# A vision transformer block: patch tokens, causal attention, top-1 routed expert MLP

A Trainium2 kernel in raw Bass, and a series of changes to it. Each change is traced through the code, then its result is given.

The kernel turns a batch of two images into 512 tokens in four tiles of 128, then runs layer norms, causal attention and a feed-forward layer in which one expert is chosen per token. The list `ORDER` names stages such as `tok`, `qkv`, `scores` and `y`, and the compute engines walk it, each doing its own part of a stage. Matmul results go to two three-bank PSUM tensors `big` and two one-bank tensors `small`, whose successive uses are numbered by `BIG` and `SMALL`. Engines are ordered only by explicit semaphores: `small_full` and `big_full` announce results, and `read_by` gives the count that must be reached before the Tensor engine reuses a bank. High and low parts of operands are split into `fp32r` tensors so that matmuls keep more precision.

## The inputs

The reference program's inputs, by name, type and shape:

~~~text
x: float32 [2, 3, 64, 64]
L0_tok_ln_gamma: float32 [144]
L0_tok_ln_beta: float32 [144]
L0_tok_W: float32 [144, 192]
L0_tok_b: float32 [192]
L0_attn_W_attn: float32 [192, 576]
L0_attn_b_attn: float32 [576]
L0_attn_W_proj: float32 [192, 192]
L0_attn_b_proj: float32 [192]
L0_ffn_router_w: float32 [192, 4]
L0_ffn_router_b: float32 [4]
L0_ffn_w1: float32 [4, 192, 192]
L0_ffn_b1: float32 [4, 192]
L0_ffn_w2: float32 [4, 192, 192]
L0_ffn_b2: float32 [4, 192]
~~~

## The kernel

This version passes the check below. Parts that the changes do not touch are left out, as marked.

~~~python
import concourse.bass as bass
from concourse import mybir
from contextlib import ExitStack
def vit_tower(nc, x, tok_gamma, tok_beta, tok_w, tok_b, w_attn, b_attn, w_proj, b_proj,
              router_w, router_b, w1, b1, w2, b2, out):
    fp32 = mybir.dt.float32
    fp32r = mybir.dt.float32r
    bf16 = mybir.dt.bfloat16
    ALU = mybir.AluOpType
    ACT = mybir.ActivationFunctionType
    AX = mybir.AxisListType
    P = 128
    B, C, IMG, _ = x.shape
    PATCH = 4
    SHIFT = PATCH // 2
    G = IMG // PATCH
    ROWS = C * PATCH
    KINDS = 3
    FK = ROWS * PATCH
    F = KINDS * FK
    FB = F - P
    D = tok_w.shape[1]
    DB = D - P
    S = G * G
    TPB = S // P
    NT = B * TPB
    TOK = B * S
    H = 12
    HS = D // H
    HG = 4
    NG = H // HG
    UNITS = B * NG
    PAIRS = H // 2
    SLOT = 4 * HS
    NE, HID = router_w.shape[1], w1.shape[2]
    NH = NE * HID
    HC = NH // P
    TOK_EPS = 1e-5
    EPS = 1e-5
    SCALE = float(HS) ** -0.5
    MASKED = -1e30
    START = (36,)
    FILL = {"tok_t": (0, 2, 0, 0), "tok": (0, 13, 0, 0), "x2_t": (0, 2)}
    STEADY = {("max_t", 0): (("pv", 0), 4),
              ("qkv", 3): (("pv", 0), 4), ("scores", 2): (("pv", 0), 4)}
    OFF = float(2 ** 30)
    ctx = ExitStack()
    with ctx:
        def sb(name, shape, dt=fp32):
            return ctx.enter_context(nc.sbuf_tensor(name, shape, dt))
        def sem(name):
            return ctx.enter_context(nc.semaphore(name))
# ... lines 53 to 55 left out
        patches = sb("patches", [B * G, G, F])
        tokens = sb("tokens", [P, NT, F])
        tokw_a = sb("tokw_a", [P, D])
        tokw_b = sb("tokw_b", [FB + 1, D])
# ... lines 60 to 75 left out
        projw = sb("projw", [P, NG, TPB, D])
        projb = sb("projb", [P, D])
        w2_sb = sb("w2_sb", [P, HC, D])
        b2_sb = sb("b2_sb", [NE, D])
# ... lines 80 to 93 left out
        first_wins = sb("first_wins", [P, TPB, NE])
        stats = sb("stats", [P, NT, 6])
        mv = sb("mv", [P, NT, 2])
        var_eps = sb("var_eps", [P, NT])
        rstd = sb("rstd", [P, NT])
        xn = sb("xn", [P, NT, D])
        xs = sb("xs", [P, NT, 2, D], fp32r)
        xt = sb("xt", [P, 3, TOK], fp32r)
        ft_a = sb("ft_a", [P, TOK])
        ft_b = sb("ft_b", [FB + 1, TOK])
        h = sb("h", [P, NT, D])
        halves = sb("halves", [P, 2, 2 * H, 4, HS], fp32r)
        qk_t = sb("qk_t", [P, NG, 4, TOK], fp32r)
        v_aug = sb("v_aug", [P, NT, 2 * H + 1, HS])
        neg_max = sb("neg_max", [P, 2, TPB, HG])
        max_parts = sb("max_parts", [P, 2, TPB, 2, HG], bf16)
        max_t = sb("max_t", [2 * HG, 2, S], bf16)
        probs = sb("probs", [P, 2, HG * (S + P)])
        recip = sb("recip", [P, 2, P])
        ctx_t = sb("ctx_t", [P, B, NG, P])
        best = sb("best", [P, NT])
        tie = sb("tie", [P, NT, NE])
        onehot = sb("onehot", [P, NT, NE])
        onehot_t = sb("onehot_t", [NE, TOK], fp32r)
        others_t = sb("others_t", [NE + 2, TOK], fp32r)
        hidden = sb("hidden", [P, B, HC, S])
        skip = sb("skip", [P, NT, D])
        result = sb("result", [P, NT, D])
        big = [ctx.enter_context(nc.psum_tensor(f"big{i}", [P, 3 * 512], fp32)) for i in range(2)]
        small = [ctx.enter_context(nc.psum_tensor(f"small{i}", [P, 512], fp32)) for i in range(2)]
        ORDER = []
        ORDER += [(stage, int(n)) for stage, n in (use.split() for use in (
            "tok_t 0, tok_t 1, tok 0, tok 1, split 0, x2_t 0, x2_t 1, tok_t 2, tok_t 3, qkv 0, tok 2, tok 3, low 0, xn 1, qkv 1, v 0, low 1,"
            "v 1, turn 0, turn 1, split 1,"
            "scores 0, x2_t 2, x2_t 3, qkv 2, low 2, v 2, max_t 0, weights 0, scores 1, expo 0, qkv 3, low 3, v 3, max_t 1, turn 2, scores 2, turn 3, pv 0, max_t 2, expo 1,"
            "scores 3, expo 2, pv 1, max_t 3, scores 4, expo 3, pv 2, max_t 4, scores 5, expo 4,"
            "proj 0, pv 3, max_t 5, expo 5, norm 0, split 2, pv 4, x3_t 0, pv 5, route 0, hidden 0, proj 1, more 0,"
            "onehot_t 0, more 1, mask 0, norm 1, split 3, y 0, x3_t 1, y 1, route 1, hidden 1, onehot_t 1,"
            "more 2, more 3, mask 1, y 2, y 3").split(","))]
        BIG = [use for use in ORDER if use[0] in ("qkv", "turn", "scores", "expo", "x3_t", "hidden")]
        def small_bank(use):
            if use[0] in ("tok_t", "tok", "x2_t", "y"):
                return use[1] % 2
            return int(use[0] == "pv" and use[1] < UNITS - 1 or use in (("route", 0), ("onehot_t", 0)))
        SMALL = [[use for use in ORDER if use not in BIG and use[0] not in ("v", "low", "xn", "split", "weights", "norm", "more", "mask") and small_bank(use) == w]
                 for w in range(2)]
        def big_use(what):
            n = BIG.index(what)
            return n % 2, n // 2
        def small_use(what):
            w = 0 if what in SMALL[0] else 1
            return w, SMALL[w].index(what)
        img_in, up_in, zero_in = sem("img_in"), sem("up_in"), sem("zero_in")
        first_in = sem("first_in")
        pad_done = sem("pad_done")
        patches_done = sem("patches_done")
        tokens_in = [sem(f"tokens_in{t}") for t in range(NT)]
        tokw_in, qkvw_in, projw_in, rw_in = sem("tokw_in"), sem("qkvw_in"), sem("projw_in"), sem("rw_in")
        projb_in, h_biased = sem("projb_in"), sem("h_biased")
        w1_in, w2_in = sem("w1_in"), sem("w2_in")
        gb_in = sem("gb_in")
        consts = sem("consts")
        idents = sem("idents")
        ones_set = sem("ones_set")
        ftb_full, ftb_done = sem("ftb_full"), sem("ftb_done")
        stats_done, aggr_done = sem("stats_done"), sem("aggr_done")
        dve_step = sem("dve_step")
        pool_step = sem("pool_step")
        var_done = sem("var_done")
# ... lines 163 to 189 left out
        small_full = [sem(f"small_full{i}") for i in range(2)]
        h_in, h_out, logit_in, max_done = sem("h_in"), sem("h_out"), sem("logit_in"), sem("max_done")
        warm_set, recip_done, proj_zero = sem("warm_set"), sem("recip_done"), sem("proj_zero")
        block = ctx.enter_context(nc.Block())
        def cols(t):
            return slice(P * t, P * t + P)
        def regroup(queue, t):
            i0 = B * (G // TPB) * (t % TPB) + t // TPB
            queue.dma_start(tokens[:, t, :],
                            patches[i0:i0 + B * (G // TPB) - 1:B, :, :]).then_inc(tokens_in[t], 16)
        def load_chunks(queue, dst, rows, done, blocks=1):
            for c, p0, r0, r1 in ((0, 0, 0, P), (1, 0, P, D), (1, DB, 0, DB), (2, 0, DB, D)):
                d = dst[p0:p0 + r1 - r0, c, :]
                if blocks > 1:
                    d = d.rearrange("d (e n) -> d e n", e=blocks)
                queue.dma_start(d, rows(slice(r0, r1))).then_inc(done, 16)
        @block.sync
        def _(sp):
            x_rows = x.rearrange("b c (i r) w -> b i c (r w)", r=PATCH)
            for b in range(B):
                sp.dma_start(img[b:B * G:B, :, :].rearrange("i (c r) w -> i c (r w)", c=C),
                             x_rows[b]).then_inc(img_in, 16)
            sp.dma_start(first_up[:, :, SHIFT:PATCH, :], x[:, :, 0:SHIFT, :]).then_inc(first_in, 16)
            planes = tok_w.rearrange("(q c) n -> c q n", c=F // 16)
            sp.dma_start(tokw_a[:], planes[0:P // 16]).then_inc(tokw_in, 16)
            sp.dma_start(tokw_b[0:FB, :], planes[P // 16:]).then_inc(tokw_in, 16)
            sp.wait_ge(patches_done, 4)
            for t in (0, 2):
                regroup(sp, t)
            sp.dma_start(tokw_b[FB:FB + 1, :], tok_b.rearrange("(a n) -> a n", a=1)).then_inc(tokw_in, 16)
            load_chunks(sp, qkvw, lambda r: w_attn[r], qkvw_in)
            sp.wait_ge(bias_split, 1)
            for i in range(2):
                sp.dma_start(qkv_bias[i:i + 1, :].bitcast(fp32), bias_parts[:, i, 0:NB1].bitcast(fp32)).then_inc(bias_rows, 16)
                sp.dma_start(r_bias[i:i + 1, :].bitcast(fp32), bias_parts[0:NE, i, NB1 + NB2:].bitcast(fp32)).then_inc(bias_rows, 16)
            sp.dma_start(projb[:], b_proj.rearrange("(a n) -> a n", a=1).to_broadcast([P, D])).then_inc(projb_in, 16)
            sp.wait_ge(proj_zero, 1)
            heads = w_proj.rearrange("(g j d) n -> j d g n", g=NG, j=HG)
            for j in range(HG):
                for i in range(TPB):
                    p0 = HS * (TPB * j + i)
                    sp.dma_start(projw[p0:p0 + HS, :, i, :], heads[j]).then_inc(projw_in, 16)
            load_chunks(sp, rw, lambda r: router_w[r], rw_in)
            w1_v = w1.rearrange("e d n -> d e n")
            load_chunks(sp, w1_sb, lambda r: w1_v[r], w1_in, NE)
            sp.dma_start(w2_sb[:], w2.rearrange("e n d -> (e n) d").rearrange("(c p) d -> p c d", p=P))\
                .then_inc(w2_in, 16)
            sp.dma_start(b2_sb[:], b2).then_inc(w2_in, 16)
            sp.wait_ge(hid_set, 1)
            for i in range(2):
                sp.dma_start(hid_rows[NE + i:NE + i + 1, :].bitcast(fp32),
                             bias_parts[:, i, NB1:NB1 + NB2].bitcast(fp32)).then_inc(hid_b1, 16)
            for t in range(NT):
                sp.wait_ge(result_done, t + 1)
                sp.dma_start(out[t // TPB, cols(t % TPB), :], result[:, t, :]).then_inc(out_done, 16)
            sp.wait_ge(out_done, 16 * NT)
        @block.gpsimd
        def _(pool):
            step = [0]
            def link(ins):
                step[0] += 1
                ins.then_inc(pool_step, 1)
                pool.wait_ge(pool_step, step[0])
# ... lines 253 to 263 left out
            pool.wait_ge(bias_zero, 1)
            with nc.allow_non_contiguous_dma(reason="small vectors"):
                pool.dma_start(bias_in[:, 0:NB1], b_attn.rearrange("(p c) -> p c", c=NB1)).then_inc(bias_loaded, 16)
                pool.dma_start(bias_in[:, NB1:NB1 + NB2],
# ... lines 268 to 280 left out
            def rstds(b):
                n_rstd[0] += 1
                pool.wait_ge(var_done, n_rstd[0])
                s = slice(TPB * b, TPB * b + TPB)
                nc.gpsimd.tensor_tensor(rstd[:, s], var_eps[:, s], minus_half[:], ALU.pow).then_inc(rstd_done, 1)
            def causal(u):
                pool.wait_ge(exp_done, u + 1)
                on = probs[:, u % 2, 0:HG * S].rearrange("p (g q) -> p g q", g=HG)[:, :, 0:P]
                off = probs[:, u % 2, HG * S:].rearrange("p (g q) -> p g q", g=HG)
                for blk in (on, off):
                    nc.gpsimd.affine_select(out=blk, in_=blk, compare_op=ALU.is_ge, fill=0.0, base=0,
                                            pattern=[[0, HG], [1, P]], channel_multiplier=-1)\
                        .then_inc(causal_done, 1)
            def skips(b):
                pool.wait_ge(xn_done, 2 * NT + TPB * b + TPB)
                s = slice(TPB * b, TPB * b + TPB)
                nc.gpsimd.tensor_tensor(skip[:, s, :], h[:, s, :], xn[:, s, 0:D], ALU.add)\
                    .then_inc(skip_done, 1)
            def low_halves(lo, w, hi, c):
                return nc.gpsimd.tensor_tensor(lo[:, c, :], w[:, c, :], hi[:, c, :].bitcast(fp32), ALU.subtract)
            rstds(0)
            rstds(1)
            for stage, n in ORDER:
# ... lines 304 to 317 left out
                if stage == "weights":
                    pool.wait_ge(projb_in, 16)
                    for b in range(B):
                        pool.wait_ge(xn_done, NT + TPB * b + TPB)
                        s = slice(TPB * b, TPB * b + TPB)
                        nc.gpsimd.tensor_tensor(h[:, s, :], h[:, s, :], projb[:].unsqueeze(1).to_broadcast([P, TPB, D]),
# ... lines 324 to 334 left out
        def _(act):
            def affine_in(n, vec):
                planes = vec.rearrange("(q c a) -> c q a", c=F // 16, a=1)
                with nc.allow_non_contiguous_dma(reason="a small vector"):
                    act.dma_start(gb_a[:, n:n + 1], planes[0:P // 16]).then_inc(gb_in, 16)
                    act.dma_start(gb_b[0:FB, n:n + 1], planes[P // 16:]).then_inc(gb_in, 16)
            for b in range(B):
                rows = x[b, :, SHIFT:IMG - SHIFT, :].rearrange("c (i r) w -> i c (r w)", r=PATCH)
                act.dma_start(img_up[B + b:B * G:B, :, :].rearrange("i (c r) w -> i c (r w)", c=C),
                              rows).then_inc(up_in, 16)
            affine_in(0, tok_gamma)
            act.wait_ge(patches_done, 4)
            regroup(act, 1)
            affine_in(1, tok_beta)
            act.wait_ge(warm_set, 1)
            nc.scalar.activation(first_act[:], warm[:, 0:1], ACT.Identity)
            def small_in(what):
                w, n = small_use(what)
                act.wait_ge(small_full[w], n + 1)
                return w
            def tok_turned(t):
                w = small_in(("tok_t", t))
                nc.scalar.activation(ft_a[:, cols(t)], small[w][:, 0:P], ACT.Identity, bias=gb_a[:, 1:2],
                                     scale=gb_a[:, 0:1]).then_inc(ft_done, 1)
            def turned_copy(t):
                w = small_in(("x2_t", t))
                nc.scalar.activation(xt[:, :, cols(t)], small[w][:, 0:3 * P].rearrange("p (c q) -> p c q", c=3),
                                     ACT.Copy).then_inc(x2t_done, 1)
            def x_high(n):
                for t in range(TPB * (n % B), TPB * (n % B) + TPB):
                    act.wait_ge(xn_done, NT * (1 + n // B) + t + 1)
                    nc.scalar.activation(xs[:, t, 0, :], xn[:, t, :], ACT.Copy).then_inc(xhi_done, 1)
            def split_high(t):
                a, n = big_use(("qkv", t))
                act.wait_ge(qk_full, t + 1)
                if t >= 2:
                    a2, n2 = big_use(("turn", t - 2))
                    act.wait_ge(big_full[a2], n2 + 1)
                q = big[a][:, 0:D].rearrange("p (n d) -> p n d", n=H)
                k = big[a][:, D:2 * D].rearrange("p (n d) -> p n d", n=H)
                nc.scalar.activation(halves[:, t % 2, 0:H, 0:2, :], q.unsqueeze(2).to_broadcast([P, H, 2, HS]),
                                     ACT.Copy).then_inc(hi_done, 1)
                nc.scalar.activation(halves[:, t % 2, H:2 * H, 0:4:2, :],
                                     k.unsqueeze(2).to_broadcast([P, H, 2, HS]), ACT.Copy).then_inc(hi_done, 1)
            def values_in(t):
                a, n = big_use(("qkv", t))
                act.wait_ge(big_full[a], n + 1)
                v = big[a][:, 512:512 + D].rearrange("p (n d) -> p n d", n=H)
                nc.scalar.activation(v_aug[:, t, 1:2 * H:2, :], v, ACT.Copy).then_inc(v_done, 1)
            def turned_halves(t):
                a, m = big_use(("turn", t))
                for g in (0, 2):
                    if g == 0:
                        act.wait_ge(turn_full, 2 * t + 1)
                    else:
                        act.wait_ge(big_full[a], m + 1)
                    nc.scalar.activation(qk_t[:, g, :, cols(t)],
                                         big[a][:, 512 * g:512 * g + 512].rearrange("p (n q) -> p n q", n=4),
                                         ACT.Copy).then_inc(turned[g], 1)
            def max_rows(u):
                w = small_in(("max_t", u))
                if u >= 2:
                    a, n = big_use(("expo", u - 2))
                    act.wait_ge(big_full[a], n + 1)
                src = small[w][0:2 * HG, 0:P].bitcast(bf16)
                nc.scalar.activation(max_t[:, u % 2, :], src, ACT.Copy).then_inc(maxt_done, 1)
            def exps(u):
                a, n = big_use(("expo", u))
                act.wait_ge(big_full[a], n + 1)
                if u >= 2:
                    w, m = small_use(("pv", u - 2))
                    act.wait_ge(small_full[w], m + 1)
                nc.scalar.activation(probs[:, u % 2, :], big[a][:, :], ACT.Exp, scale=SCALE).then_inc(exp_done, 1)
            def gelu(b):
                a, _ = big_use(("hidden", b))
                for c in range(0, HC, 2):
                    act.wait_ge(hidden_full, (HC * b + c) // 2 + 1)
                    nc.scalar.activation(hidden[:, b, c:c + 2, :],
                                         big[a][:, S * c:S * (c + 2)].rearrange("p (c q) -> p c q", c=2),
                                         ACT.Gelu).then_inc(hidden_done, 1)
            def qkvw_high(c):
                nc.scalar.activation(qkvw_hi[:, c, :], qkvw[:, c, :], ACT.Copy).then_inc(qkvw_hi_done, 1)
            act.wait_ge(gb_in, 16 * 4)
            act.wait_ge(ones_set, 2)
            for stage, n in ORDER:
                if stage == "tok_t":
                    tok_turned(n)
                if (stage, n) == ("tok_t", 1):
                    act.wait_ge(qkvw_in, 16 * 4)
                    qkvw_high(0)
                    qkvw_high(1)
                if stage == "weights":
                    act.wait_ge(rw_in, 16 * 4)
                    nc.scalar.activation(rw_hi[:], rw[:], ACT.Copy).then_inc(weights_hi, 1)
                    act.wait_ge(w2_in, 16 * 2)
                    nc.scalar.activation(b2_hi[:], b2_sb[:], ACT.Copy).then_inc(weights_hi, 1)
                    act.wait_ge(w1_in, 16 * 4)
                    for c in range(3):
                        nc.scalar.activation(w1_hi[:, c, :], w1_sb[:, c, :], ACT.Copy).then_inc(weights_hi, 1)
                if stage == "split":
                    x_high(n)
                if (stage, n) == ("split", 0):
                    qkvw_high(2)
                if stage == "tok" and n >= TPB:
                    w = small_in(("tok", n))
                    act.wait_ge(stats_done, NT + n + 1)
                    nc.scalar.activation(h[:, n, :], small[w][:, 0:D], ACT.Copy).then_inc(h_in, 1)
                if stage == "x2_t":
                    turned_copy(n)
                if stage == "qkv":
                    split_high(n)
                if stage == "v":
                    values_in(n)
                if stage == "turn":
                    turned_halves(n)
                if stage == "max_t":
                    max_rows(n)
                if stage == "expo":
                    exps(n)
                if stage == "x3_t":
                    a, m = big_use(("x3_t", n))
                    act.wait_ge(big_full[a], m + 1)
                    for i in range(TPB):
                        nc.scalar.activation(xt[:, :, cols(TPB * n + i)],
                                             big[a][:, 512 * i:512 * i + 3 * P].rearrange("p (c q) -> p c q", c=3),
                                             ACT.Copy).then_inc(x3t_done, 1)
                if stage == "mask":
                    gelu(n)
        @block.vector
        def _(dve):
            step = [0]
            def link(ins):
                step[0] += 1
                ins.then_inc(dve_step, 1)
                dve.wait_ge(dve_step, step[0])
            def small_in(what):
                w, n = small_use(what)
                dve.wait_ge(small_full[w], n + 1)
                return w
            def big_in(what):
                a, n = big_use(what)
                dve.wait_ge(big_full[a], n + 1)
                return a
# ... lines 478 to 483 left out
            def patch_view(k, j0=0):
                return patches[:, j0:G, FK * k:FK * k + FK].rearrange("p j (r c) -> p j r c", c=PATCH)
# ... lines 486 to 500 left out
            def variances(b, eps):
                ts = range(TPB * b, TPB * b + TPB)
                stats_of[0] += TPB
                dve.wait_ge(stats_done, stats_of[0])
                for t in ts:
                    nc.vector.bn_aggr(mv[:, t, :], stats[:, t, :]).then_inc(aggr_done, 1)
                dve.wait_ge(aggr_done, stats_of[0])
                nc.vector.tensor_scalar(var_eps[:, ts[0]:ts[-1] + 1], mv[:, ts[0]:ts[-1] + 1, 1], eps, None,
                                        ALU.add).then_inc(var_done, 1)
            def normalise(src, b, width):
                n_rstd[0] += 1
                dve.wait_ge(rstd_done, n_rstd[0])
                for t in range(TPB * b, TPB * b + TPB):
                    nc.vector.tensor_scalar(xn[:, t, 0:width], src[:, t, :], mv[:, t, 0:1], rstd[:, t:t + 1],
                                            ALU.subtract, ALU.mult).then_inc(xn_done, 1)
            def split_low(t):
                a, _ = big_use(("qkv", t))
                dve.wait_ge(hi_done, 2 * t + 2)
                q = big[a][:, 0:D].rearrange("p (n d) -> p n d", n=H)
                k = big[a][:, D:2 * D].rearrange("p (n d) -> p n d", n=H)
                wide = [P, H, 2, HS]
                for x_, rows, slots in ((q, slice(0, H), slice(2, 4)), (k, slice(H, 2 * H), slice(1, 4, 2))):
                    nc.vector.tensor_tensor(
                        halves[:, t % 2, rows, slots, :], x_.unsqueeze(2).to_broadcast(wide),
                        halves[:, t % 2, rows, 0, :].bitcast(fp32).unsqueeze(2).to_broadcast(wide),
                        ALU.subtract).then_inc(lo_done, 1)
            def turned_halves(t):
                a, _ = big_use(("turn", t))
                dve.wait_ge(turn_full, 2 * t + 2)
                nc.vector.tensor_copy(qk_t[:, 1, :, cols(t)],
                                      big[a][:, 512:2 * 512].rearrange("p (n q) -> p n q", n=4)).then_inc(turned[1], 1)
# ... lines 532 to 547 left out
            def context(u):
                w = small_in(("pv", u))
                nc.vector.reciprocal(recip[:, u % 2, :], small[w][:, P:2 * P]).then_inc(recip_done, 1)
                dve.wait_ge(recip_done, u + 1)
                nc.vector.tensor_tensor(ctx_t[:, u // NG, u % NG, :], small[w][:, 0:P], recip[:, u % 2, :],
                                        ALU.mult).then_inc(pv_out, 1)
            def attention_out(b):
                w = small_in(("proj", b))
                dve.wait_ge(h_biased, b + 1)
                s = slice(TPB * b, TPB * b + TPB)
                nc.vector.tensor_tensor(h[:, s, :], small[w][:, 0:TPB * D].rearrange("p (t d) -> p t d", t=TPB),
                                        h[:, s, :], ALU.add).then_inc(h_out, 1)
                dve.wait_ge(h_out, b + 1)
                for t in (TPB * b, TPB * b + 1):
                    nc.vector.bn_stats(stats[:, t, :], h[:, t, :]).then_inc(stats_done, 1)
            def route(b):
                w = small_in(("route", b))
                s = slice(TPB * b, TPB * b + TPB)
                logit = small[w][:, 0:TPB * NE].rearrange("p (t e) -> p t e", t=TPB)
                top = best[:, s].unsqueeze(2).to_broadcast([P, TPB, NE])
                link(nc.vector.tensor_reduce(best[:, s], logit, AX.X, ALU.max))
                nc.vector.tensor_tensor(tie[:, s, :], logit, top, ALU.is_equal).then_inc(logit_in, 1)
                dve.wait_ge(logit_in, b + 1)
                link(nc.vector.tensor_tensor(tie[:, s, :], tie[:, s, :], first_wins[:], ALU.mult))
                link(nc.vector.tensor_reduce(best[:, s], tie[:, s, :], AX.X, ALU.max))
                nc.vector.tensor_tensor(onehot[:, s, :], tie[:, s, :], top, ALU.is_equal)\
                    .then_inc(onehot_done, 1)
            def onehot_rows(b):
                w = small_in(("onehot_t", b))
                s = slice(S * b, S * b + S)
                dve.wait_ge(others_set, 1)
                nc.vector.tensor_scalar(others_t[0:NE, s], small[w][0:NE, 0:S], 1.0, None,
                                        ALU.subtract).then_inc(onehott_done, 1)
                nc.vector.tensor_copy(onehot_t[:, s], small[w][0:NE, 0:S]).then_inc(onehott_done, 1)
            def last_sum(t):
                w = small_in(("y", t))
                dve.wait_ge(skip_done, t // TPB + 1)
                nc.vector.tensor_tensor(result[:, t, :], small[w][:, 0:D], skip[:, t, :],
                                        ALU.add).then_inc(result_done, 1)
            nc.vector.memset(v_aug[:, :, 0:2 * H + 1:2, :], 0.0).then_inc(ones_set, 1)
# ... lines 588 to 590 left out
            nc.vector.tensor_tensor(bias_parts[:, 1, :], bias_in[:], bias_parts[:, 0, :].bitcast(fp32),
                                    ALU.subtract).then_inc(bias_split, 1)
            nc.vector.memset(ones_r[:].bitcast(fp32), 1.0).then_inc(ones_set, 1)
            def tok_turned(t):
                dve.wait_ge(gb_in, 16 * 4)
                dve.wait_ge(ones_set, 1)
                dve.wait_ge(ftb_full, t + 1)
                nc.vector.tensor_scalar(ft_b[0:FB, cols(t)], big[1][0:FB, 512 * (t % 2):512 * (t % 2) + P],
                                        gb_b[:, 0:1], gb_b[:, 1:2], ALU.mult, ALU.add).then_inc(ftb_done, 1)
            for b in range(B):
                for t in (TPB * b, TPB * b + 1):
                    dve.wait_ge(tokens_in[t], 16)
                    nc.vector.bn_stats(stats[:, t, :], tokens[:, t, :]).then_inc(stats_done, 1)
                variances(b, TOK_EPS)
                if b == 0:
                    normalise(tokens, b, F)
            for stage, n in ORDER:
                if stage == "tok":
                    w = small_in(("tok", n))
                    nc.vector.bn_stats(stats[:, n, :], small[w][:, 0:D]).then_inc(stats_done, 1)
                if stage == "proj":
                    attention_out(n)
                if stage == "tok" and n % TPB == TPB - 1:
                    variances(n // TPB, EPS)
                    if n < TPB:
                        for t in (n - 1, n):
                            w, _ = small_use(("tok", t))
                            nc.vector.tensor_copy(h[:, t, :], small[w][:, 0:D]).then_inc(h_in, 1)
                        dve.wait_ge(h_in, n + 1)
                        normalise(h, 0, D)
                if stage == "xn":
                    dve.wait_ge(h_in, TPB * (n + 1))
                    normalise(h, n, D)
                if stage == "proj":
                    variances(n, EPS)
                if stage == "tok_t":
                    tok_turned(n)
                if (stage, n) == ("tok_t", 1):
                    normalise(tokens, 1, F)
                if stage == "norm":
                    normalise(h, n, D)
                if stage == "split":
                    for t in range(TPB * (n % B), TPB * (n % B) + TPB):
                        dve.wait_ge(xhi_done, NT * (n // B) + t + 1)
                        nc.vector.tensor_tensor(xs[:, t, 1, :], xn[:, t, :], xs[:, t, 0, :].bitcast(fp32),
                                                ALU.subtract).then_inc(xlo_done, 1)
                    if n == 0:
                        dve.wait_ge(qkvw_hi_done, 2)
                        nc.vector.tensor_tensor(qkvw_lo[:, 1, :], qkvw[:, 1, :], qkvw_hi[:, 1, :].bitcast(fp32),
                                                ALU.subtract).then_inc(qkvw_lo_rest, 1)
                if (stage, n) == ("turn", 3):
                    nc.vector.memset(others_t[:].bitcast(fp32), 1.0).then_inc(others_set, 1)
                    dve.wait_ge(consts, 4)
                    nc.vector.tensor_copy(hid_rows[:], expert_rows[:]).then_inc(hid_set, 1)
                if stage == "low":
                    split_low(n)
                if stage == "turn":
                    turned_halves(n)
                if stage == "scores":
                    maxima(n)
                if stage == "pv":
                    context(n)
                if stage == "route":
                    route(n)
                if stage == "onehot_t":
                    onehot_rows(n)
                if stage == "y":
                    last_sum(n)
        @block.tensor
        def _(pe):
            def read_by(what):
                stage, n = what
                return {
                    "tok_t": (ft_done, n + 1), "tok": (h_in, n + 1), "x2_t": (x2t_done, n + 1),
                    "qkv": (lo_done, 2 * n + 2), "turn": (turned[0], n + 1),
                    "scores": (max_done, 2 * n + 2), "max_t": (maxt_done, n + 1),
                    "expo": (exp_done, n + 1), "pv": (pv_out, n + 1),
                    "proj": (h_out, n + 1),
                    "x3_t": (x3t_done, 2 * n + 2), "route": (logit_in, n + 1),
                    "onehot_t": (onehott_done, 2 * n + 2), "hidden": (hidden_done, HC // 2 * (n + 1)),
                    "y": (result_done, n + 1),
                }[stage]
            def ready(what):
                w, n = small_use(what)
                if n:
                    pe.wait_ge(*read_by(SMALL[w][n - 1]))
                return w
            def big_ready(what):
                a, n = big_use(what)
                if n:
                    last = BIG[2 * (n - 1) + a]
                    pe.wait_ge(*read_by(last))
                    if last[0] == "qkv":
                        pe.wait_ge(v_done, last[1] + 1)
                    if last[0] == "turn":
                        pe.wait_ge(turned[1], last[1] + 1)
                        pe.wait_ge(turned[2], last[1] + 1)
                return a
            def mm(o, l, r, start=True, stop=True, **k):
                return nc.tensor.matmul(o, l, r, start=start, stop=stop, **k)
            def turn_tokens(t):
                w = ready(("tok_t", t))
                nc.tensor.transpose(small[w][:, 0:P], xn[:, t, 0:P], ident[:]).then_inc(small_full[w], 1)
                if t >= 2:
                    pe.wait_ge(ftb_done, t - 1)
                nc.tensor.transpose(big[1][0:FB, 512 * (t % 2):512 * (t % 2) + P], xn[:, t, P:F], ident[:])\
                    .then_inc(ftb_full, 1)
            def turn_rows(o, t):
                rows = xs[:, t, :, :].rearrange("p s d -> p (s d)")
                for c in range(3):
                    last = nc.tensor.transpose(o[:, P * c:P * c + P].bitcast(fp32r), rows[:, P * c:P * c + P],
                                               ident_r[:])
                return last
            def products(c0, c1, w_hi, w_lo):
                return [(k, w[:, k, c0:c1]) for k, w in ((0, w_hi), (1, w_hi), (2, w_hi), (0, w_lo), (1, w_lo))]
            def rows_out(what, xa, xb, wa, wb, width):
                w = ready(what)
                t = what[1]
                mm(small[w][:, 0:width], xa[:, cols(t)], wa, stop=False)
                mm(small[w][:, 0:width], xb[:, cols(t)], wb, start=False).then_inc(small_full[w], 1)
            def qkv(t, o, c0, c1):
                a, _ = big_use(("qkv", t))
                mm(big[a][:, o:o + c1 - c0], ones_r[:], qkv_bias[:, c0:c1], stop=False)
                for n, (k, w) in enumerate(products(c0, c1, qkvw_hi, qkvw_lo)):
                    if t == 0 and n == 3:
                        pe.wait_ge(qkvw_lo_done, 1)
                        pe.wait_ge(qkvw_lo_rest, 1)
                    last = mm(big[a][:, o:o + c1 - c0], xt[:, k, cols(t)], w, start=False, stop=(n == 4))
                return last
# ... lines 720 to 732 left out
            def qk(hd, which, b, c0, c1):
                r = SLOT * (hd % 2)
                return qk_t[r:r + SLOT, hd // HG, 2 * which + hd % HG // 2, S * b + c0:S * b + c1]
            def scores(u):
                a = big_ready(("scores", u))
                b, g = u // NG, u % NG
# ... lines 739 to 756 left out
            def max_rows(u):
                w = ready(("max_t", u))
                pe.wait_ge(max_split, u + 1)
                for i in range(TPB):
                    last = nc.tensor.transpose(
                        small[w][0:2 * HG, 64 * i:64 * i + 64].bitcast(bf16),
                        max_parts[:, u % 2, i, :, :].rearrange("p s g -> p (s g)"), ident_b[:])
                last.then_inc(small_full[w], 1)
# ... lines 765 to 768 left out
                def place(j, k0):
                    c = (512 * (j % 2) + S * (j // 2)) if k0 == 0 else 1024 + P * (2 * (j % 2) + j // 2)
                    return big[a][:, c:c + S - k0]
# ... lines 772 to 802 left out
            def project(b):
                w = ready(("proj", b))
                pe.wait_ge(pv_out, NG * (b + 1))
                for g in range(NG):
                    last = mm(small[w][:, 0:TPB * D], ctx_t[:, b, g, :],
                              projw[:, g, :, :].rearrange("p i n -> p (i n)"), start=(g == 0), stop=(g == NG - 1))
                last.then_inc(small_full[w], 1)
            def hidden_in(b, chunks):
                a, _ = big_use(("hidden", b))
                s = slice(S * b, S * b + S)
                for c in chunks:
                    o = big[a][:, S * c:S * c + S]
                    for n, (k, w) in enumerate(products(P * c, P * c + P, w1_hi, w1_lo)):
                        mm(o, w, xt[:, k, s], start=(c % 2 == 0 and n == 0), skip_group_check=True)
            def mask_experts(b, chunks):
                a, _ = big_use(("hidden", b))
                pe.wait_ge(onehott_done, 2 * b + 1)
                s = slice(S * b, S * b + S)
                for c in chunks:
                    last = mm(big[a][:, S * c:S * c + S], hid_rows[:, P * c:P * c + P], others_t[:, s],
                              start=False, skip_group_check=True)
                last.then_inc(hidden_full, 1)
            def experts_out(t):
                w = ready(("y", t))
                b = t // TPB
                pe.wait_ge(onehott_done, 2 * b + 2)
                mm(small[w][:, 0:D], onehot_t[:, cols(t)], b2_hi[:], stop=False)
                mm(small[w][:, 0:D], onehot_t[:, cols(t)], b2_lo[:], start=False, stop=False)
                for c in range(HC):
                    if c % 2 == 0:
                        pe.wait_ge(hidden_done, (HC * b + c) // 2 + 1)
                    last = mm(small[w][:, 0:D], hidden[:, b, c, cols(t % TPB)], w2_sb[:, c, :],
                              start=False, stop=(c == HC - 1))
                last.then_inc(small_full[w], 1)
            def keep_warm(n):
                for i in range(n):
                    mm(big[1][:, 1024:1536], warm[:, 0:P], warm[:])
# ... lines 840 to 843 left out
            for stage, n in ORDER:
# ... lines 845 to 859 left out
                if stage == "x2_t":
                    w = ready(("x2_t", n))
                    pe.wait_ge(xlo_done, n + 1)
                    turn_rows(small[w], n).then_inc(small_full[w], 1)
                    if n < TPB:
                        keep_warm(FILL["x2_t"][n])
                if stage == "qkv":
# ... lines 867 to 869 left out
                    if n == 1:
                        pe.wait_ge(ftb_done, NT)
                    pe.wait_ge(x2t_done, n + 1)
                    qkv(n, 0, 0, 2 * D).then_inc(qk_full, 1)
                if stage == "v":
                    a, _ = big_use(("qkv", n))
                    qkv(n, 512, 2 * D, 3 * D).then_inc(big_full[a], 1)
                if stage == "turn":
                    turn_halves(n)
# ... lines 879 to 891 left out
                if stage == "x3_t":
                    a = big_ready(("x3_t", n))
                    pe.wait_ge(xlo_done, NT + TPB * (n + 1))
                    turn_rows(big[a], TPB * n)
                    turn_rows(big[a][:, 512:], TPB * n + 1).then_inc(big_full[a], 1)
# ... lines 897 to 931 left out
_INS = ['x', 'L0_tok_ln_gamma', 'L0_tok_ln_beta', 'L0_tok_W', 'L0_tok_b', 'L0_attn_W_attn', 'L0_attn_b_attn',
        'L0_attn_W_proj', 'L0_attn_b_proj', 'L0_ffn_router_w', 'L0_ffn_router_b', 'L0_ffn_w1', 'L0_ffn_b1',
        'L0_ffn_w2', 'L0_ffn_b2']
def kernel(**inputs):
# ... lines 936 to 941 left out
    for name in _INS:
        a = _np.ascontiguousarray(inputs[name])
        arrays[f"in_{name}_dram"] = a
        args.append(nc.dram_tensor(f"in_{name}_dram", a.shape, _mybir.dt.from_np(a.dtype), kind="ExternalInput").ap())
    out = nc.dram_tensor("out_dram", (2, 256, 192), _mybir.dt.float32, kind="ExternalOutput").ap()
# ... lines 947 to 950 left out
~~~

## The check

Each version is built for the chip and then run in the instruction-level simulator with its race detector on. The run must end, and the outputs must be finite and agree with the reference within bounds. A version can fail by a data race (a PSUM bank conflict among them), a semaphore race, a deadlock, NaN or inf, wrong values, a read of memory that it has not written, or a refusal by the build. The simulator fills memory that was never written with NaN and refuses most reads of bytes that still belong to an earlier tile.

## Change 1, to the kernel above

~~~diff
--- before.py
+++ after.py
@@ -437,7 +437,6 @@
                     qkvw_high(2)
                 if stage == "tok" and n >= TPB:
                     w = small_in(("tok", n))
-                    act.wait_ge(stats_done, NT + n + 1)
                     nc.scalar.activation(h[:, n, :], small[w][:, 0:D], ACT.Copy).then_inc(h_in, 1)
                 if stage == "x2_t":
                     turned_copy(n)
~~~

The change removes the Activation engine's wait on `stats_done` ahead of its copy of `small[w]` into `h` for the last two `tok` tiles. Two things are to be checked: whether the Vector engine's `bn_stats` read of `small[w]` is still ordered before the `x2_t` transposes that overwrite that bank, and whether each `h_in` count still stands for the copies its waiters need.

`SMALL[0]` begins `tok_t 0`, `tok 0`, `x2_t 0`, `tok_t 2`, `tok 2`, `x2_t 2`. Before `x2_t 2` the Tensor engine waits for `h_in` at 3 and, by `pe.wait_ge(xlo_done, n + 1)`, for 3. That third Vector subtract follows `variances(1, EPS)`, which waits for `stats_done` at 8, so `bn_stats` has finished before the overwrite.

`h_in` gets two Vector increments and two from Activation. `x2_t 0` and `x2_t 1` wait for 1 and 2 ahead of `tok 2`, so 3 and 4 still stand for tiles 2 and 3.

There remains the bank itself. For `tok 2` both engines call `small_in`, and `small_full[0]` at 5 releases both. `bn_stats` and the Activation copy then read `small[0][:, 0:D]` on 128 partitions. Activation's preceding wait, `qk_full` at 1, concerns `qkv 0`, which comes earlier. The Trainium skill's page "PSUM — Partial Sum Buffer" counts two engines' simultaneous reads of one bank and quadrant as a collision. The two reads of `small[0]` are unordered, which is a data race.

Verdict: it fails with a data race.

Result: the version failed with a data race.

~~~text
PsumBankConflict: PSUM bank conflict (core 0): Activation READ(small0) and the earlier DVE READ(small0) both use PSUM bank 6, partitions 0-31, and nothing orders them: the earlier instruction is DVE instruction #44 and engine Activation is only synchronized with DVE instructions through #42. Two engines may not access one 2048-byte PSUM bank within the same 32-partition quadrant at the same time, reads included and whether or not their bytes overlap (here partitions 0-127 on DVE and 0-127 on Activation): the bank is one single-ported RAM per partition and the hardware does not arbitrate. On trn2 the NEFF runs to completion and NRT reports TRAINIUM_NC_ERROR_TYPE_PSUM_COLLISION (NRT_EXEC_COMPLETED_WITH_ERR, code 1004), a colliding read can return corrupted data and a colliding Activation or DVE write is mostly dropped; measured for every pairing of a PE write, an Activation read or write and a DVE read or write in one block, clean across quadrants and across banks. Order the two with a semaphore wait, or put them on different banks. (neuron-cc's scheduler fences such pairs, in a pass concourse does not run; Tile serializes the accesses to each PSUM bank.)
[cut]
~~~

## Change 2, to the kernel above

~~~diff
--- before.py
+++ after.py
@@ -612,15 +612,11 @@
                     attention_out(n)
                 if stage == "tok" and n % TPB == TPB - 1:
                     variances(n // TPB, EPS)
-                    if n < TPB:
-                        for t in (n - 1, n):
-                            w, _ = small_use(("tok", t))
-                            nc.vector.tensor_copy(h[:, t, :], small[w][:, 0:D]).then_inc(h_in, 1)
-                        dve.wait_ge(h_in, n + 1)
-                        normalise(h, 0, D)
-                if stage == "xn":
-                    dve.wait_ge(h_in, TPB * (n + 1))
-                    normalise(h, n, D)
+                    for t in (n - 1, n):
+                        w, _ = small_use(("tok", t))
+                        nc.vector.tensor_copy(h[:, t, :], small[w][:, 0:D]).then_inc(h_in, 1)
+                    dve.wait_ge(h_in, n + 1)
+                    normalise(h, n // TPB, D)
                 if stage == "proj":
                     variances(n, EPS)
                 if stage == "tok_t":
@@ -642,7 +638,7 @@
                     nc.vector.memset(others_t[:].bitcast(fp32), 1.0).then_inc(others_set, 1)
                     dve.wait_ge(consts, 4)
                     nc.vector.tensor_copy(hid_rows[:], expert_rows[:]).then_inc(hid_set, 1)
-                if stage == "low":
+                if stage == "qkv":
                     split_low(n)
                 if stage == "turn":
                     turned_halves(n)
~~~

The change has the Vector engine copy every `tok` pair into `h` and normalise it there, drops its `xn` branch, and runs `split_low` at `qkv`. Two things are to be checked: whether each tile of `h` has one writer, or ordered writers, across the Vector and Activation streams, and whether `split_low(0)` gets its `hi_done` count without needing later Vector work.

The Activation branch `if stage == "tok" and n >= TPB:` stays, and copies `small[w][:, 0:D]` into `h[:, 2, :]` and `h[:, 3, :]` once `stats_done` is 7 and 8. The Vector loop `for t in (n - 1, n):` now also runs at `tok 3` and writes the same two tiles from the same banks. Activation's copy of tile 2 cannot start before the Vector `bn_stats` of that tile. After that instruction Vector waits for `small_full[1]` at 5 and for its own `stats_done` and `aggr_done` at 8, none of which follows the Activation copy.

Both copies of tile 2 therefore read `small[0]` with nothing between them, and two engines reading one PSUM bank in the same quadrant collide. Their writes to `h[:, 2, :]` are unordered too, but each copy reads its source before it stores.

`split_low(0)` waits for `hi_done` at 2. `split_high(0)` raises it after `qk_full` at 1, from `qkv 0`, which precedes `tok 2`, so that wait is met. The race on `small[0]` decides.

Verdict: it fails with a data race.

Result: the version failed with a data race.

~~~text
PsumBankConflict: PSUM bank conflict (core 0): DVE READ(small0) and the earlier Activation READ(small0) both use PSUM bank 6, partitions 0-31, and nothing orders them: the earlier instruction is Activation instruction #22 and engine DVE is only synchronized with Activation instructions through #21. Two engines may not access one 2048-byte PSUM bank within the same 32-partition quadrant at the same time, reads included and whether or not their bytes overlap (here partitions 0-127 on Activation and 0-127 on DVE): the bank is one single-ported RAM per partition and the hardware does not arbitrate. On trn2 the NEFF runs to completion and NRT reports TRAINIUM_NC_ERROR_TYPE_PSUM_COLLISION (NRT_EXEC_COMPLETED_WITH_ERR, code 1004), a colliding read can return corrupted data and a colliding Activation or DVE write is mostly dropped; measured for every pairing of a PE write, an Activation read or write and a DVE read or write in one block, clean across quadrants and across banks. Order the two with a semaphore wait, or put them on different banks. (neuron-cc's scheduler fences such pairs, in a pass concourse does not run; Tile serializes the accesses to each PSUM bank.)
[cut]
~~~

## Change 3, to the kernel above

~~~diff
--- before.py
+++ after.py
@@ -612,15 +612,11 @@
                     attention_out(n)
                 if stage == "tok" and n % TPB == TPB - 1:
                     variances(n // TPB, EPS)
-                    if n < TPB:
-                        for t in (n - 1, n):
-                            w, _ = small_use(("tok", t))
-                            nc.vector.tensor_copy(h[:, t, :], small[w][:, 0:D]).then_inc(h_in, 1)
-                        dve.wait_ge(h_in, n + 1)
-                        normalise(h, 0, D)
-                if stage == "xn":
-                    dve.wait_ge(h_in, TPB * (n + 1))
-                    normalise(h, n, D)
+                    for t in (n - 1, n):
+                        w, _ = small_use(("tok", t))
+                        nc.vector.tensor_copy(h[:, t, :], small[w][:, 0:D]).then_inc(h_in, 1)
+                    dve.wait_ge(h_in, n + 1)
+                    normalise(h, n // TPB, D)
                 if stage == "proj":
                     variances(n, EPS)
                 if stage == "tok_t":
~~~

The change makes the Vector engine copy both `tok` pairs into `h` and normalise each at the pair's second `tok`, in place of its separate `xn` branch. Two things are to be checked: whether `h_in` at `n + 1` proves that the copies read by `normalise` have finished, and whether all writes to `h[:, 2]` and `h[:, 3]` are ordered across engines.

`h_in` gets two Vector increments at `tok 1` and two more at `tok 3`. Activation keeps its branch `if stage == "tok" and n >= TPB:` and adds two, so six in all. At n = 3 the line `dve.wait_ge(h_in, n + 1)` asks for 4. The first two plus both copies of tile 2 reach 4 with tile 3 not copied, so the count does not prove what `normalise` needs.

Tile 2 of `h` is written by Activation after `stats_done` at 7, and by the Vector `tensor_copy`. Vector raises that 7 itself with `bn_stats`. From there to its copy it waits for `small_full[1]` at 5, `stats_done` at 8 and `aggr_done` at 8, none of which waits for the Activation copy.

The two copies thus write `h[:, 2, :]` unordered, and before storing they both read `small[0][:, 0:D]`. The Trainium skill's page "PSUM — Partial Sum Buffer" makes that read pair a collision. It is met ahead of the `h_in` fault because the copy of tile 2 precedes that wait.

Verdict: it fails with a data race.

Result: the version failed with a data race.

~~~text
PsumBankConflict: PSUM bank conflict (core 0): DVE READ(small0) and the earlier Activation READ(small0) both use PSUM bank 6, partitions 0-31, and nothing orders them: the earlier instruction is Activation instruction #22 and engine DVE is only synchronized with Activation instructions through #19. Two engines may not access one 2048-byte PSUM bank within the same 32-partition quadrant at the same time, reads included and whether or not their bytes overlap (here partitions 0-127 on Activation and 0-127 on DVE): the bank is one single-ported RAM per partition and the hardware does not arbitrate. On trn2 the NEFF runs to completion and NRT reports TRAINIUM_NC_ERROR_TYPE_PSUM_COLLISION (NRT_EXEC_COMPLETED_WITH_ERR, code 1004), a colliding read can return corrupted data and a colliding Activation or DVE write is mostly dropped; measured for every pairing of a PE write, an Activation read or write and a DVE read or write in one block, clean across quadrants and across banks. Order the two with a semaphore wait, or put them on different banks. (neuron-cc's scheduler fences such pairs, in a pass concourse does not run; Tile serializes the accesses to each PSUM bank.)
[cut]
~~~

## Change 4, to the kernel above

~~~diff
--- before.py
+++ after.py
@@ -123,9 +123,9 @@
         small = [ctx.enter_context(nc.psum_tensor(f"small{i}", [P, 512], fp32)) for i in range(2)]
         ORDER = []
         ORDER += [(stage, int(n)) for stage, n in (use.split() for use in (
-            "tok_t 0, tok_t 1, tok 0, tok 1, split 0, x2_t 0, x2_t 1, tok_t 2, tok_t 3, qkv 0, tok 2, tok 3, low 0, xn 1, qkv 1, v 0, low 1,"
-            "v 1, turn 0, turn 1, split 1,"
-            "scores 0, x2_t 2, x2_t 3, qkv 2, low 2, v 2, max_t 0, weights 0, scores 1, expo 0, qkv 3, low 3, v 3, max_t 1, turn 2, scores 2, turn 3, pv 0, max_t 2, expo 1,"
+            "tok_t 0, tok_t 1, tok 0, tok 1, split 0, x2_t 0, x2_t 1, tok_t 2, tok_t 3, qkv 0, qkv 1, tok 2, tok 3,"
+            "v 0, v 1, turn 0, split 1, turn 1,"
+            "scores 0, x2_t 2, x2_t 3, qkv 2, v 2, max_t 0, weights 0, scores 1, expo 0, qkv 3, v 3, max_t 1, turn 2, scores 2, turn 3, pv 0, max_t 2, expo 1,"
             "scores 3, expo 2, pv 1, max_t 3, scores 4, expo 3, pv 2, max_t 4, scores 5, expo 4,"
             "proj 0, pv 3, max_t 5, expo 5, norm 0, split 2, pv 4, x3_t 0, pv 5, route 0, hidden 0, proj 1, more 0,"
             "onehot_t 0, more 1, mask 0, norm 1, split 3, y 0, x3_t 1, y 1, route 1, hidden 1, onehot_t 1,"
@@ -135,7 +135,7 @@
             if use[0] in ("tok_t", "tok", "x2_t", "y"):
                 return use[1] % 2
             return int(use[0] == "pv" and use[1] < UNITS - 1 or use in (("route", 0), ("onehot_t", 0)))
-        SMALL = [[use for use in ORDER if use not in BIG and use[0] not in ("v", "low", "xn", "split", "weights", "norm", "more", "mask") and small_bank(use) == w]
+        SMALL = [[use for use in ORDER if use not in BIG and use[0] not in ("v", "split", "weights", "norm", "more", "mask") and small_bank(use) == w]
                  for w in range(2)]
         def big_use(what):
             n = BIG.index(what)
@@ -218,11 +218,11 @@
                 regroup(sp, t)
             sp.dma_start(tokw_b[FB:FB + 1, :], tok_b.rearrange("(a n) -> a n", a=1)).then_inc(tokw_in, 16)
             load_chunks(sp, qkvw, lambda r: w_attn[r], qkvw_in)
+            sp.dma_start(projb[:], b_proj.rearrange("(a n) -> a n", a=1).to_broadcast([P, D])).then_inc(projb_in, 16)
             sp.wait_ge(bias_split, 1)
             for i in range(2):
                 sp.dma_start(qkv_bias[i:i + 1, :].bitcast(fp32), bias_parts[:, i, 0:NB1].bitcast(fp32)).then_inc(bias_rows, 16)
                 sp.dma_start(r_bias[i:i + 1, :].bitcast(fp32), bias_parts[0:NE, i, NB1 + NB2:].bitcast(fp32)).then_inc(bias_rows, 16)
-            sp.dma_start(projb[:], b_proj.rearrange("(a n) -> a n", a=1).to_broadcast([P, D])).then_inc(projb_in, 16)
             sp.wait_ge(proj_zero, 1)
             heads = w_proj.rearrange("(g j d) n -> j d g n", g=NG, j=HG)
             for j in range(HG):
@@ -435,10 +435,6 @@
                     x_high(n)
                 if (stage, n) == ("split", 0):
                     qkvw_high(2)
-                if stage == "tok" and n >= TPB:
-                    w = small_in(("tok", n))
-                    act.wait_ge(stats_done, NT + n + 1)
-                    nc.scalar.activation(h[:, n, :], small[w][:, 0:D], ACT.Copy).then_inc(h_in, 1)
                 if stage == "x2_t":
                     turned_copy(n)
                 if stage == "qkv":
@@ -612,15 +608,11 @@
                     attention_out(n)
                 if stage == "tok" and n % TPB == TPB - 1:
                     variances(n // TPB, EPS)
-                    if n < TPB:
-                        for t in (n - 1, n):
-                            w, _ = small_use(("tok", t))
-                            nc.vector.tensor_copy(h[:, t, :], small[w][:, 0:D]).then_inc(h_in, 1)
-                        dve.wait_ge(h_in, n + 1)
-                        normalise(h, 0, D)
-                if stage == "xn":
-                    dve.wait_ge(h_in, TPB * (n + 1))
-                    normalise(h, n, D)
+                    for t in (n - 1, n):
+                        w, _ = small_use(("tok", t))
+                        nc.vector.tensor_copy(h[:, t, :], small[w][:, 0:D]).then_inc(h_in, 1)
+                    dve.wait_ge(h_in, n + 1)
+                    normalise(h, n // TPB, D)
                 if stage == "proj":
                     variances(n, EPS)
                 if stage == "tok_t":
@@ -642,7 +634,7 @@
                     nc.vector.memset(others_t[:].bitcast(fp32), 1.0).then_inc(others_set, 1)
                     dve.wait_ge(consts, 4)
                     nc.vector.tensor_copy(hid_rows[:], expert_rows[:]).then_inc(hid_set, 1)
-                if stage == "low":
+                if stage == "qkv":
                     split_low(n)
                 if stage == "turn":
                     turned_halves(n)
~~~

The change reorders `ORDER` without `low` and `xn`, moves all `tok` copies into `h` to the Vector engine, runs `split_low` at `qkv`, and issues the `projb` load earlier. Two things are to be checked: whether every wait in the new order is met by work not queued behind it, and whether `qkv 1` writes `big[1]` only after `tok_turned` has read it.

`BIG` and `SMALL` never held `low` or `xn` and keep their sequences, so all bank counts stand. On Vector, `split_low(1)` waits for `hi_done` at 4, and `split_high(1)` for `qk_full` at 2. The Tensor engine's `qkv 1` waits for `x2t_done` at 2 and `ftb_done` at 4, raised at `x2_t 1` and `tok_t 3`, ahead of `qkv 0`. Then `tok 2` and `tok 3` need `ft_done` at 3 and 4, from `tok_t 2` and `tok_t 3`. `h_in` has four increments, all Vector's, so 4 means four finished copies, and Vector alone reads the `tok` results in `small`. `x_high(1)` waits for `xn_done` at 7 and 8, raised at `tok 3`, before `split 1`. `projb_in` gets 16 from one load. None of these waits looks forward.

`tok_turned` reads `big[1]` from column 0 for even tiles and 512 for odd ones. `qkv 1` is entry 1 of `BIG` and writes `big[1]` columns 0 to 383. `ftb_done` rises once per `tok_turned`, so `pe.wait_ge(ftb_done, NT)` with `NT` = 4 proves that all four reads have finished.

Verdict: it passes the check.

Result: the version passed the check.

## Change 5, to the kernel above

~~~diff
--- before.py
+++ after.py
@@ -642,7 +642,7 @@
                     nc.vector.memset(others_t[:].bitcast(fp32), 1.0).then_inc(others_set, 1)
                     dve.wait_ge(consts, 4)
                     nc.vector.tensor_copy(hid_rows[:], expert_rows[:]).then_inc(hid_set, 1)
-                if stage == "low":
+                if stage == "qkv":
                     split_low(n)
                 if stage == "turn":
                     turned_halves(n)
~~~

The change makes the Vector engine call `split_low` at the `qkv` entries of `ORDER` instead of at the `low` entries. Two things are to be checked: whether the `hi_done` count that `split_low(0)` awaits can be reached before the Vector engine handles `tok 2` and `tok 3`, and whether `lo_done` still rises in the order that `read_by` assumes for `qkv`.

The printed Vector loop does nothing else at `qkv`. `low 2` and `low 3` directly follow their `qkv` entries, and only `v 0`, for which Vector has no branch, stands between `qkv 1` and `low 1`. So only `split_low(0)` moves, ahead of `tok 2` and `tok 3`. It waits for `hi_done` at 2, raised by the two copies of `split_high(0)`, which waits for `qk_full` at 1. Activation runs these before its own `stats_done` wait at `tok 2`. Vector's `tok 2` starts with `small_full[0]` at 5, a count the Tensor engine raises after `qkv 0`, so `qkv 0` cannot depend on it. Vector's part, `qkvw_lo_rest`, is issued at `split 0`. The count is reached.

Each `split_low` adds 2 to `lo_done`, giving 2, 4, 6, 8 for tiles 0 to 3, and `read_by` asks for `2 * n + 2`. `turn 0`, the next use of `big[0]`, thus still waits for the reads of tile 0. Those cover columns 0 to 383, while `v 0` writes from column 512, another bank.

Verdict: it passes the check.

Result: the version passed the check.
